# A change to a kernel

A Trainium2 kernel in Tile. Each change is traced through the code before it is run; then its result is given, and at the end why.

## The inputs

From the reference program:

~~~python
kernel_name = 'mk_sandwich_d1_jaxref_r4_06d1b7'
~~~

The reference program's inputs, by name, type and shape:

~~~text
L0_attn_x: float32 [8, 512, 256]
L0_attn_in_proj_w: float32 [1024, 256]
L0_attn_conv_w: float32 [512, 1, 4]
L0_attn_conv_b: float32 [512]
L0_attn_x_proj_w: float32 [33, 512]
L0_attn_dt_proj_w: float32 [512, 1]
L0_attn_dt_proj_b: float32 [512]
L0_attn_A_log: float32 [512, 16]
L0_attn_D: float32 [512]
L0_attn_out_proj_w: float32 [256, 512]
L0_ffn_Wq: float32 [16, 256, 64]
L0_ffn_Wk: float32 [16, 256, 64]
L0_ffn_Wv: float32 [16, 8, 256, 64]
L0_ffn_Wo: float32 [16, 8, 64, 256]
L0_ffn_Wsel_v: float32 [16, 8, 256]
L0_ffn_Wsel_o: float32 [16, 8, 256]
L0_ffn_ln1_g: float32 [256]
L0_ffn_ln1_b: float32 [256]
L0_ffn_ln2_g: float32 [256]
L0_ffn_ln2_b: float32 [256]
L0_ffn_W1: float32 [256, 1024]
L0_ffn_b1: float32 [1024]
L0_ffn_W2: float32 [1024, 256]
L0_ffn_b2: float32 [256]
~~~

## The kernel

This version passes the check below.

~~~python
import heapq
from contextlib import ExitStack
import concourse.bass as bass
import concourse.tile as tile
from concourse import mybir
from concourse._compat import with_exitstack
from concourse.masks import make_identity
F32 = mybir.dt.float32
AF = mybir.ActivationFunctionType
ALU = mybir.AluOpType
AX = mybir.AxisListType
PSUM = bass.MemoryType.PSUM
P = 128
B, S, D = 8, 512, 256
ND = D // P
NT = S // P
DI, NS, KC = 512, 16, 4
NC = DI // P
NG = 2
H, HP, E, F = 16, 64, 8, 1024
NF = F // P
NROT, BASE = 32, 10000.0
EPS = 1e-5
X0 = 6.5
S0 = 0.99849881774
FAR = 1e30
STEP = 9.6
MANUAL = {mybir.EngineType.PE, mybir.EngineType.DVE, mybir.EngineType.Activation, mybir.EngineType.Pool}
CW, CB, DTB, DD, AL = 0, 4, 5, 6, 7
NCH = AL + NS
class _Norm:
    def __init__(self, nc, const, pool):
        self.nc, self.pool = nc, pool
        self.power = const.tile([P, NT], F32, name="minus_half")
        nc.gpsimd.memset(self.power, -0.5)
    def __call__(self, out, rows):
        nc, n = self.nc, len(rows)
        st = self.pool.tile([P, n, 6], F32, tag="ln_st", name="ln_st")
        mv = self.pool.tile([P, n, 2], F32, tag="ln_mv", name="ln_mv")
        rs = self.pool.tile([P, n], F32, tag="ln_rs", name="ln_rs")
        for i, r in enumerate(rows):
            nc.vector.bn_stats(st[:, i, :], r)
            nc.vector.bn_aggr(mv[:, i, :], st[:, i, :])
            yield 0.7
        nc.vector.tensor_scalar(rs, mv[:, :, 1], EPS, None, ALU.add)
        nc.gpsimd.tensor_tensor(rs, rs, self.power[:, :n], ALU.pow)
        yield 2.2
        for i, r in enumerate(rows):
            nc.vector.tensor_scalar(
                out[:, i, :], r, mv[:, i, 0:1], rs[:, i : i + 1], ALU.subtract, ALU.mult
            )
            yield 0.7
class _Order:
    def __init__(self):
        self.now, self.n, self.queue = 0.0, 0, []
    def pe(self, us):
        self.now += us
    def after(self, us, do):
        heapq.heappush(self.queue, (self.now + us, self.n, do))
        self.n += 1
    def start(self, parts, us=0.0):
        def go():
            wait = next(parts, None)
            if wait is not None:
                self.after(wait, go)
        self.after(us, go)
    def run(self, until=None):
        while self.queue and (self.queue[0][0] <= self.now if until is None else not until()):
            at, _, do = heapq.heappop(self.queue)
            self.now = max(self.now, at)
            do()
@with_exitstack
def kernel_body(
    ctx: ExitStack,
    tc: tile.TileContext,
    x: bass.AP,
    m_in: bass.AP,
    m_chan: bass.AP,
    m_x: bass.AP,
    m_dt: bass.AP,
    m_out: bass.AP,
    wqk: bass.AP,
    wv: bass.AP,
    wo: bass.AP,
    wsel: bass.AP,
    w1: bass.AP,
    b1: bass.AP,
    w2: bass.AP,
    rows: bass.AP,
    rope: bass.AP,
    turn: bass.AP,
    out: bass.AP,
):
    nc = tc.nc
    const = ctx.enter_context(tc.tile_pool(name="const", bufs=1))
    small = ctx.enter_context(tc.tile_pool(name="small", bufs=4))
    ident = const.tile([P, P], F32, name="ident")
    make_identity(nc, ident)
    norm = _Norm(nc, const, small)
    args = (x, m_in, m_chan, m_x, m_dt, m_out, wqk, wv, wo, wsel, w1, b1, w2, rows, rope, turn)
    _layers(tc, ident, norm, *args, out)
def _layers(
    tc, ident, norm, x, m_in, m_chan, m_x, m_dt, m_out, wqk, wv, wo, wsel, w1, b1, w2, rows, rope,
    turn, out,
):
    nc = tc.nc
    with ExitStack() as ctx:
        pool = lambda name, bufs, **kw: ctx.enter_context(tc.tile_pool(name=name, bufs=bufs, **kw))
        const = pool("const1", 1)
        wpool = pool("weights", 2)
        seq = pool("seq", 2)
        big = pool("big", 6)
        half = pool("half", 5)
        work = pool("work", 2)
        one = pool("one", 1)
        step = pool("step", 2)
        small = pool("small1", 4)
        psum = pool("psum", 3, space=PSUM)
        psum_a = pool("psum_a", 1, space=PSUM)
        x1_d = [tc.dram_tile([P, NT, D], F32, name=f"x1_d_{b}") for b in range(B)]
        go_d = [tc.dram_tile([H * E, S], F32, name=f"go_d_{b}") for b in range(B)]
        bc_d = [tc.dram_tile([2 * NS + 1, S], F32, name=f"bc_d_{b}") for b in range(B)]
        wqk_d = [tc.dram_tile([P, 2, ND, P], F32, name=f"wqk_d_{i}") for i in range(H // 2)]
        chan = const.tile([P, NC, NCH], F32, name="chan")
        nc.sync.dma_start(out=chan, in_=m_chan)
        w_x = const.tile([P, NC, 2 * NS + 1], F32, name="w_x")
        nc.sync.dma_start(out=w_x, in_=m_x)
        w_dt = const.tile([P, NC], F32, name="w_dt")
        nc.sync.dma_start(out=w_dt, in_=m_dt.rearrange("o (m p) -> p (o m)", p=P))
        decay = const.tile([P, NC, NS], F32, name="decay")
        nc.scalar.activation(decay, chan[:, :, AL : AL + NS], AF.Exp)
        nc.vector.tensor_scalar(decay, decay, -1.0, None, ALU.mult)
        w_sel = const.tile([P, ND, 2 * H * E], F32, name="w_sel")
        nc.sync.dma_start(out=w_sel, in_=wsel)
        angle = const.tile([P, 2, 1, S], F32, name="angle")
        nc.sync.dma_start(out=angle[:, :, 0, :], in_=rope)
        half_turn = const.tile([P, P], F32, name="half_turn")
        nc.sync.dma_start(out=half_turn, in_=turn)
        b1_t = const.tile([P, NF], F32, name="b1_t")
        nc.sync.dma_start(out=b1_t, in_=b1)
        rows_t = const.tile([P, 5, D], F32, name="rows_t")
        nc.sync.dma_start(
            out=rows_t.rearrange("p r d -> p (r d)"), in_=rows.to_broadcast([P, 5 * D])
        )
        g1, o1, g2, o2, b2_t = (rows_t[:, i : i + 1, :].to_broadcast([P, NT, D]) for i in range(5))
        order = const.tile([P, E], F32, name="order")
        for e in range(E):
            nc.gpsimd.memset(order[:, e : e + 1], float(E - e))
        def scale_queries():
            for i in range(H // 2):
                w = wpool.tile([P, 2, ND, P], F32, tag="wqk", name=f"wqk_s_{i}")
                nc.sync.dma_start(out=w, in_=wqk[i])
                nc.vector.tensor_scalar(w[:, 0], w[:, 0], HP**-0.5, None, ALU.mult)
                nc.sync.dma_start(out=wqk_d[i], in_=w)
        def banks(name):
            return psum.tile([P, 2, S], F32, tag="mm", name=name)
        def to_features(to, frm, name):
            ps = banks(f"ps_tr_{name}")
            for c in range(ND):
                for t in range(NT):
                    nc.tensor.transpose(ps[:, c, bass.ts(t, P)], frm[:, t, bass.ts(c, P)], ident)
            nc.scalar.copy(to, ps)
        das = [const.tile([P, NG, S], F32, name=f"da_{i}") for i in range(2)]
        for da in das:
            nc.gpsimd.memset(da[:, :, 0:1], 0.0)
        n = NT * 2 * H
        state = {}
        order_of = _Order()
        pe, after = order_of.pe, order_of.after
        def mamba(b):
            xin = big.tile([P, NT, D], F32, tag="big", name=f"xin_{b}")
            nc.sync.dma_start(out=xin, in_=x[b].rearrange("(t p) d -> p t d", p=P))
            xn = big.tile([P, NT, D], F32, tag="big", name=f"xn_m_{b}")
            yield 0.1
            yield from norm(xn, [xin[:, t, :] for t in range(NT)])
            xt = one.tile([P, ND, S], F32, tag="xt_m", name=f"xt_m_{b}")
            to_features(xt, xn, f"m_{b}")
            pe(1.05)
            yield 1.5
            def project(m):
                w = wpool.tile([P, ND, 2 * P], F32, tag="w_m", name=f"w_in_{b}_{m}")
                nc.sync.dma_start(out=w, in_=m_in[:, :, m * P : (m + 2) * P])
                ps = banks(f"ps_in_{b}_{m}")
                for i in range(2):
                    for c in range(ND):
                        nc.tensor.matmul(
                            ps[:, i, :], lhsT=w[:, c, bass.ts(i, P)], rhs=xt[:, c, :],
                            start=(c == 0), stop=(c == ND - 1),
                        )
                pe(3.42)
                return ps
            xc = one.tile([P, NC, S], F32, tag="xc", name=f"xc_{b}")
            raw = []
            for m in range(0, NC, 2):
                ps = project(m)
                raw.append(big.tile([P, 2, S], F32, tag="big", name=f"raw_{b}_{m}"))
                nc.scalar.copy(raw[-1], ps)
                yield 1.5
            for m in range(NC):
                src, to = raw[m // 2][:, m % 2, :], xc[:, m, :]
                tap = lambda k: chan[:, m, CW + k : CW + k + 1]
                nc.vector.tensor_scalar(
                    to, src, tap(KC - 1), chan[:, m, CB : CB + 1], ALU.mult, ALU.add
                )
                for k in range(KC - 1):
                    yield 0.8
                    late = KC - 1 - k
                    nc.vector.scalar_tensor_tensor(
                        to[:, late:], src[:, : S - late], tap(k), to[:, late:], ALU.mult, ALU.add
                    )
                yield 0.8
            nc.scalar.activation(xc, xc, AF.Silu)
            yield 4.0
            px = banks(f"ps_x_{b}")
            for m in range(NC):
                nc.tensor.matmul(
                    px[: 2 * NS + 1, 0, :], lhsT=w_x[:, m, :], rhs=xc[:, m, :],
                    start=(m == 0), stop=(m == NC - 1),
                )
            pe(3.42)
            bcd = half.tile([2 * NS + 1, S], F32, tag="half", name=f"bcd_{b}")
            nc.scalar.copy(bcd, px[: 2 * NS + 1, 0, :])
            nc.sync.dma_start(out=bc_d[b], in_=bcd)
            row = half.tile([P, S], F32, tag="half", name=f"row_{b}")
            nc.sync.dma_start(
                out=row, in_=bc_d[b][2 * NS : 2 * NS + 1, :].to_broadcast([P, S])
            )
            yield 8.0
            dt = one.tile([P, NC, S], F32, tag="dt", name=f"dt_{b}")
            dtx = one.tile([P, NC, S], F32, tag="dtx", name=f"dtx_{b}")
            us, lns = [], []
            for m in range(0, NC, 2):
                u = big.tile([P, 2, S], F32, tag="big", name=f"u_{b}_{m}")
                for i in range(2):
                    v = dict(scale=w_dt[:, m + i : m + i + 1], bias=chan[:, m + i, DTB : DTB + 1])
                    nc.scalar.activation(u[:, i, :], row, AF.Abs, **v)
                    nc.scalar.activation(dt[:, m + i, :], row, AF.Relu, **v)
                    yield 1.4
                nc.scalar.activation(u, u, AF.Exp, scale=-1.0)
                us.append(u)
                yield 1.1
            for m in range(0, NC, 2):
                lns.append(big.tile([P, 2, S], F32, tag="big", name=f"ln_{b}_{m}"))
                nc.scalar.activation(lns[-1], us[m // 2], AF.Ln, bias=1.0)
            yield 2.5
            for m in range(0, NC, 2):
                two, u, ln = slice(m, m + 2), us[m // 2], lns[m // 2]
                w = big.tile([P, 2, S], F32, tag="big", name=f"w_{b}_{m}")
                nc.vector.tensor_scalar(w, u, 1.0, 1.0, ALU.add, ALU.subtract)
                yield 1.2
                nc.vector.tensor_tensor(u, u, w, ALU.subtract)
                yield 1.2
                nc.vector.tensor_tensor(ln, ln, u, ALU.add)
                yield 1.2
                nc.vector.tensor_tensor(dt[:, two], dt[:, two], ln, ALU.add)
                yield 1.2
                nc.vector.tensor_tensor(dtx[:, two], dt[:, two], xc[:, two], ALU.mult)
                yield 1.2
                for i in range(2):
                    nc.scalar.mul(xc[:, m + i, :], xc[:, m + i, :], chan[:, m + i, DD : DD + 1])
            def decays(k):
                g, m = k // NC * NG, k % NC
                for j in range(NG):
                    nc.scalar.activation(
                        das[k % 2][:, j, 1:S], dt[:, m, 1:S], AF.Exp,
                        scale=decay[:, m, g + j : g + j + 1],
                    )
            def add(k, h, j):
                nc.gpsimd.dma_start(out=xc[:, k % NC, :], in_=h[:, j, :], accum_op=ALU.add)
            scanning.add(b)
            steps = NS // NG * NC
            decays(0)
            hs = {}
            for k in range(steps):
                g, m = k // NC * NG, k % NC
                if m == 0:
                    bt = step.tile([P, NG, S], F32, tag="bt", name=f"bt_{b}_{g}")
                    ct = step.tile([P, NG, S], F32, tag="ct", name=f"ct_{b}_{g}")
                    for to, r in ((bt, g), (ct, NS + g)):
                        nc.sync.dma_start(
                            out=to.rearrange("p n s -> p (n s)"),
                            in_=bc_d[b][r : r + NG, :].rearrange("n s -> (n s)").unsqueeze(0)
                            .to_broadcast([P, NG * S]),
                        )
                h = hs[k] = step.tile([P, NG, S], F32, tag="h", bufs=4, name=f"h_{b}_{k}")
                nc.vector.tensor_tensor(
                    h, bt, dtx[:, m : m + 1, :].to_broadcast([P, NG, S]), ALU.mult
                )
                if k:
                    add(k - 1, hs[k - 1], 0)
                if k > 1:
                    add(k - 2, hs.pop(k - 2), 1)
                yield STEP * 0.3
                flat = h.rearrange("p n s -> p (n s)")
                nc.vector.tensor_tensor_scan(
                    flat, das[k % 2].rearrange("p n s -> p (n s)"), flat, 0.0, ALU.mult, ALU.add
                )
                if k + 1 < steps:
                    decays(k + 1)
                yield STEP * 0.4
                nc.vector.tensor_tensor(h, h, ct, ALU.mult)
                yield STEP * 0.3
            add(steps - 1, hs[steps - 1], 0)
            add(steps - 2, hs[steps - 2], 1)
            add(steps - 1, hs[steps - 1], 1)
            sz = []
            for m in range(0, NC, 2):
                ps = project(NC + m)
                sz.append(big.tile([P, 2, S], F32, tag="big", name=f"sz_{b}_{m}"))
                nc.scalar.activation(sz[-1], ps, AF.Silu)
                yield 1.5
            xin = big.tile([P, NT, D], F32, tag="big", name=f"xin_1_{b}")
            nc.sync.dma_start(out=xin, in_=x[b].rearrange("(t p) d -> p t d", p=P))
            yield 3.0
            for m in range(0, NC, 2):
                nc.vector.tensor_tensor(xc[:, m : m + 2], xc[:, m : m + 2], sz[m // 2], ALU.mult)
                yield 1.3
            w = []
            for m in range(0, NC, 2):
                w.append(wpool.tile([P, 2, D], F32, tag="w_m", name=f"w_out_{b}_{m}"))
                nc.sync.dma_start(out=w[-1], in_=m_out[:, m : m + 2, :])
            po = banks(f"ps_out_{b}").rearrange("p a (t d) -> p (a t) d", d=D)
            for t in range(NT):
                for m in range(NC):
                    nc.tensor.matmul(
                        po[:, t, :], lhsT=xc[:, m, bass.ts(t, P)], rhs=w[m // 2][:, m % 2, :],
                        start=(m == 0), stop=(m == NC - 1),
                    )
                pe(1.71)
                if t == 1:
                    yield 0.0
            x1 = big.tile([P, NT, D], F32, tag="big", name=f"x1_{b}")
            nc.scalar.copy(x1, po)
            yield 1.2
            yield from norm(x1, [x1[:, t, :] for t in range(NT)])
            nc.vector.tensor_tensor(x1, x1, xin, ALU.add)
            nc.sync.dma_start(out=x1_d[b], in_=x1)
            yield 1.3
            xn = big.tile([P, NT, D], F32, tag="big", name=f"xn_{b}")
            yield from norm(xn, [x1[:, t, :] for t in range(NT)])
            yield 0.5
            xt = seq.tile([P, ND, S], F32, tag="xt", name=f"xt_{b}")
            to_features(xt, xn, f"g_{b}")
            pe(1.05)
            yield 2.0
            key = big.tile([P, n, E], F32, tag="big", name=f"key_{b}")
            s = big.tile([P, n, E], F32, tag="big", name=f"s_{b}")
            ps = banks(f"ps_sel_{b}")
            for t in range(NT):
                for c in range(ND):
                    nc.tensor.matmul(
                        ps[:, t // 2, bass.ts(t % 2, 2 * H * E)], lhsT=xt[:, c, bass.ts(t, P)],
                        rhs=w_sel[:, c, :], start=(c == 0), stop=(c == ND - 1),
                    )
            pe(3.42)
            flat = ps.rearrange("p a (n e) -> p (a n) e", e=E)
            nc.vector.tensor_scalar(key, flat, X0, None, ALU.min)
            nc.scalar.activation(s, flat, AF.Exp, scale=-1.0)
            yield 1.5
            nc.vector.tensor_scalar(s, s, 1.0, None, ALU.add)
            yield 1.2
            gv = seq.tile([P, NT, H, E], F32, tag="gv", name=f"gv_{b}")
            gt = half.tile([P, NT, H, E], F32, tag="half", name=f"gt_{b}")
            which = "p (t g h) e -> p t g h e"
            for g, to in ((0, gv), (1, gt)):
                mine = lambda tile: tile.rearrange(which, t=NT, g=2)[:, :, g]
                sg, kg = mine(s), mine(key)
                nc.vector.reciprocal(sg, sg)
                yield 3.3
                a = half.tile([P, NT, H, E], F32, tag="half", name=f"a_{b}_{g}")
                nc.vector.tensor_scalar(a, sg, S0, 0.0, ALU.subtract, ALU.max)
                yield 0.7
                nc.vector.scalar_tensor_tensor(kg, a, 16.0, kg, ALU.mult, ALU.add)
                yield 0.7
                for k in range(2):
                    hit = half.tile([P, NT, H, E], F32, tag="half", name=f"hit_{b}_{g}_{k}")
                    top = small.tile([P, NT, H], F32, tag="top", bufs=1, name=f"top_{b}_{g}_{k}")
                    wide = top.unsqueeze(3).to_broadcast([P, NT, H, E])
                    nc.vector.tensor_reduce(top, kg, AX.X, ALU.max)
                    yield 0.7
                    nc.vector.tensor_tensor(hit, kg, wide, ALU.is_equal)
                    yield 0.7
                    nc.vector.tensor_tensor(
                        hit, hit, order.unsqueeze(1).unsqueeze(1).to_broadcast([P, NT, H, E]),
                        ALU.mult,
                    )
                    yield 0.7
                    nc.vector.tensor_reduce(top, hit, AX.X, ALU.max)
                    yield 0.7
                    nc.vector.tensor_tensor(hit, hit, wide, ALU.is_equal)
                    yield 0.7
                    if k == 0:
                        nc.vector.scalar_tensor_tensor(kg, hit, -FAR, kg, ALU.mult, ALU.add)
                        yield 0.7
                        nc.vector.tensor_tensor(to, sg, hit, ALU.mult)
                    else:
                        nc.vector.tensor_tensor(hit, sg, hit, ALU.mult)
                        yield 0.7
                        nc.vector.tensor_tensor(to, to, hit, ALU.add)
                    yield 0.7
                if g == 0:
                    state[b] = xt, gv
            yield 1.0
            ps = banks(f"ps_go_{b}")
            for t in range(NT):
                nc.tensor.transpose(
                    ps[:, 0, bass.ts(t, P)], gt[:, t].rearrange("p h e -> p (h e)"), ident
                )
            pe(0.6)
            go = half.tile([P, S], F32, tag="half", name=f"go_{b}")
            nc.scalar.copy(go, ps[:, 0, :])
            nc.sync.dma_start(out=go_d[b], in_=go)
            gated.add(b)
        class Pair:
            def __init__(self, b, pair):
                self.b, self.pair, self.id = b, pair, f"{b}_{pair}"
                self.xt, self.gv = state[b]
                self.p, self.og = {}, {}
            def project(self):
                w = wpool.tile([P, 2, ND, P], F32, tag="wqk", name=f"wqk_{self.id}")
                nc.sync.dma_start(out=w, in_=wqk_d[self.pair])
                ps = banks(f"ps_qk_{self.id}")
                for i in range(2):
                    for c in range(ND):
                        nc.tensor.matmul(
                            ps[:, i, :], lhsT=w[:, i, c, :], rhs=self.xt[:, c, :],
                            start=(c == 0), stop=(c == ND - 1),
                        )
                pe(3.42)
                self.sin = work.tile([P, 2, S], F32, tag="p", name=f"sin_{self.id}")
                nc.vector.tensor_tensor(
                    self.sin, ps, angle[:, 1].to_broadcast([P, 2, S]), ALU.mult
                )
                self.qk = one.tile([P, 2, S], F32, tag="qk", name=f"qk_{self.id}")
                nc.vector.tensor_tensor(
                    self.qk, ps, angle[:, 0].to_broadcast([P, 2, S]), ALU.mult
                )
            def rotate(self):
                pr = banks(f"ps_turn_{self.id}")
                for i in range(2):
                    nc.tensor.matmul(
                        pr[:, i, :], lhsT=half_turn, rhs=self.sin[:, i, :], start=True, stop=True
                    )
                pe(1.71)
                nc.vector.tensor_tensor(self.qk, self.qk, pr, ALU.add)
            def scores(self, t):
                if t == 0:
                    self.pt = one.tile([P, 2, NT, S], F32, tag="pt", name=f"pt_{self.id}")
                ps = banks(f"ps_s_{self.id}_{t}")
                for j in range(2):
                    feats = slice(j * HP, j * HP + HP)
                    nc.tensor.matmul(
                        ps[:, j, :], lhsT=self.qk[feats, 0, bass.ts(t, P)], rhs=self.qk[feats, 1, :],
                        start=True, stop=True,
                    )
                pe(1.13)
                low = small.tile([P, 2], F32, tag="low", name=f"low_{self.id}_{t}")
                nc.vector.tensor_reduce(low, ps, AX.X, ALU.max, negate=True)
                p = self.p[t] = work.tile([P, 2, S], F32, tag="p", name=f"p_{self.id}_{t}")
                total = small.tile([P, 2], F32, tag="total", name=f"total_{self.id}_{t}")
                def exponentials():
                    for j in range(2):
                        nc.scalar.activation(
                            p[:, j, :], ps[:, j, :], AF.Exp, bias=low[:, j : j + 1],
                            accum_out=total[:, j : j + 1],
                        )
                def scaled():
                    nc.vector.reciprocal(total, total)
                    for j in range(2):
                        nc.scalar.mul(p[:, j, :], p[:, j, :], total[:, j : j + 1])
                after(1.3, exponentials)
                after(3.4, scaled)
            def turn_over(self, t):
                pp = banks(f"ps_pt_{self.id}_{t}")
                for j in range(2):
                    for i in range(NT):
                        nc.tensor.transpose(
                            pp[:, j, bass.ts(i, P)], self.p[t][:, j, bass.ts(i, P)], ident
                        )
                pe(1.05)
                nc.scalar.copy(
                    self.pt[:, :, :, bass.ts(t, P)], pp.rearrange("p j (i q) -> p j i q", q=P)
                )
            def values(self, k):
                if k == 0:
                    self.v = one.tile([P, 2, NT, HP], F32, tag="v", name=f"v_{self.id}")
                j, t = k // 2, k % 2 * 2
                if t == 0:
                    self.wv = wpool.tile([P, ND, E * HP], F32, tag="wv", name=f"wv_{self.id}_{j}")
                    nc.sync.dma_start(out=self.wv, in_=wv[2 * self.pair + j])
                ps = banks(f"ps_v_{self.id}_{k}")
                for i in range(2):
                    for c in range(ND):
                        nc.tensor.matmul(
                            ps[:, i, :], lhsT=self.xt[:, c, bass.ts(t + i, P)],
                            rhs=self.wv[:, c, :], start=(c == 0), stop=(c == ND - 1),
                        )
                pe(3.42)
                ve = work.tile([P, 2, E, HP], F32, tag="ve", name=f"ve_{self.id}_{k}")
                gate = self.gv[:, t : t + 2, 2 * self.pair + j, :]
                nc.vector.tensor_tensor(
                    ve, ps.rearrange("p a (e i) -> p a e i", i=HP),
                    gate.unsqueeze(3).to_broadcast([P, 2, E, HP]), ALU.mult,
                )
                nc.gpsimd.tensor_tensor(ve[:, :, 0:4], ve[:, :, 0:4], ve[:, :, 4:8], ALU.add)
                nc.gpsimd.tensor_tensor(ve[:, :, 0:2], ve[:, :, 0:2], ve[:, :, 2:4], ALU.add)
                nc.gpsimd.tensor_tensor(
                    self.v[:, j, t : t + 2, :], ve[:, :, 0], ve[:, :, 1], ALU.add
                )
            def attend(self):
                po = banks(f"ps_o_{self.id}")
                for t in range(NT):
                    for j in range(2):
                        nc.tensor.matmul(
                            po[j * HP : j * HP + HP, 0, :], lhsT=self.v[:, j, t, :],
                            rhs=self.pt[:, j, t, :], start=(t == 0), stop=(t == NT - 1),
                        )
                pe(4.4)
                self.o = one.tile([P, 1, S], F32, tag="o", name=f"o_{self.id}")
                nc.scalar.copy(self.o, po[:, 0:1, :])
                after(0.8, lambda: self.weigh(0))
                after(2.0, lambda: self.weigh(1))
            def weigh(self, q):
                gb = wpool.tile([P, 2, S], F32, tag="gb", name=f"gb_{self.id}_{q}")
                for j in range(2):
                    r = (2 * self.pair + j) * E + 2 * q
                    nc.sync.dma_start(
                        out=gb[j * HP : j * HP + HP].rearrange("p e s -> p (e s)"),
                        in_=go_d[self.b][r : r + 2, :].rearrange("e s -> (e s)")
                        .unsqueeze(0).to_broadcast([HP, 2 * S]),
                    )
                og = self.og[q] = work.tile([P, 2, S], F32, tag="og", name=f"og_{self.id}_{q}")
                nc.vector.tensor_tensor(og, self.o.to_broadcast([P, 2, S]), gb, ALU.mult)
            def add_output(self, k):
                if self.pair == 0 and k == 0:
                    sums[self.b] = psum_a.tile([P, ND, S], F32, tag="sum", name=f"ps_a_{self.b}")
                pa, q, i = sums[self.b], k // 2, k % 2
                if i == 0:
                    w = self.wo = wpool.tile(
                        [P, 2, D], F32, tag="wo", bufs=3, name=f"wo_{self.id}_{q}"
                    )
                    for j in range(2):
                        nc.sync.dma_start(
                            out=w[j * HP : j * HP + HP],
                            in_=wo[2 * self.pair + j][:, q, :].rearrange("(i p) d -> p i d", i=2),
                        )
                for c in range(ND):
                    nc.tensor.matmul(
                        pa[:, c, :], lhsT=self.wo[:, i, bass.ts(c, P)], rhs=self.og[q][:, i, :],
                        start=(self.pair == 0 and k == 0),
                        stop=(self.pair == H // 2 - 1 and k == E - 1),
                    )
                pe(1.71)
                if i == 1 and q + 2 < E // 2:
                    self.weigh(q + 2)
        def feed_forward(b, pa):
            xt, _ = state.pop(b)
            acc = big.tile([P, ND, S], F32, tag="big", name=f"acc_{b}")
            nc.vector.tensor_tensor(acc, xt, pa, ALU.add)
            yield 2.0
            while b + 2 < B and b + 2 not in scanning:
                yield 2.0
            ps = banks(f"ps_acc_{b}")
            ps = ps.rearrange("p a (t d) -> p (a t) d", d=D)
            for t in range(NT):
                for c in range(ND):
                    nc.tensor.transpose(ps[:, t, bass.ts(c, P)], acc[:, c, bass.ts(t, P)], ident)
            pe(1.05)
            y = big.tile([P, NT, D], F32, tag="big", name=f"y_{b}")
            nc.scalar.copy(y, ps)
            yield 2.0
            slow = 2.0
            for wait in norm(y, [y[:, t, :] for t in range(NT)]):
                yield wait * slow
            nc.vector.tensor_tensor(y, y, g1, ALU.mult)
            yield 1.3 * slow
            nc.vector.tensor_tensor(y, y, o1, ALU.add)
            yield 1.3 * slow
            yt = big.tile([P, ND, S], F32, tag="big", name=f"yt_{b}")
            to_features(yt, y, f"f_{b}")
            pe(1.05)
            yield 2.0
            nc.vector.tensor_tensor(y, y, b2_t, ALU.add)
            for k in range(2):
                w = big.tile([P, ND, F // 2], F32, tag="big", name=f"w1_{b}_{k}")
                nc.sync.dma_start(out=w, in_=w1[:, :, k * F // 2 : (k + 1) * F // 2])
                hid = []
                for f in range(0, NF // 2, 2):
                    ps = banks(f"ps_f1_{b}_{k}_{f}")
                    h = big.tile([P, 2, S], F32, tag="big", name=f"hid_{b}_{k}_{f}")
                    for i in range(2):
                        at = k * NF // 2 + f + i
                        for c in range(ND):
                            nc.tensor.matmul(
                                ps[:, i, :], lhsT=w[:, c, bass.ts(f + i, P)], rhs=yt[:, c, :],
                                start=(c == 0), stop=(c == ND - 1),
                            )
                        pe(1.71)
                        nc.scalar.activation(
                            h[:, i, :], ps[:, i, :], AF.Relu, bias=b1_t[:, at : at + 1]
                        )
                    hid.append(h)
                    yield 6.0
                w = big.tile([P, NF // 2, D], F32, tag="big", name=f"w2_{b}_{k}")
                nc.sync.dma_start(out=w, in_=w2[:, k * NF // 2 : (k + 1) * NF // 2, :])
                ps = banks(f"ps_f2_{b}_{k}").rearrange("p a (t d) -> p (a t) d", d=D)
                for t in range(NT):
                    for f in range(NF // 2):
                        nc.tensor.matmul(
                            ps[:, t, :], lhsT=hid[f // 2][:, f % 2, bass.ts(t, P)], rhs=w[:, f, :],
                            start=(f == 0), stop=(f == NF // 2 - 1),
                        )
                    pe(1.71)
                    if t == 1:
                        yield 0.0
                nc.vector.tensor_tensor(y, y, ps, ALU.add)
                yield 6.0
            z = big.tile([P, NT, D], F32, tag="big", name=f"z_{b}")
            x1 = big.tile([P, NT, D], F32, tag="big", name=f"x1_f_{b}")
            nc.sync.dma_start(out=x1, in_=x1_d[b])
            for wait in norm(z, [y[:, t, :] for t in range(NT)]):
                yield wait * slow
            nc.vector.tensor_tensor(z, z, g2, ALU.mult)
            yield 1.3 * slow
            nc.vector.tensor_tensor(z, z, o2, ALU.add)
            yield 1.3 * slow
            for wait in norm(z, [z[:, t, :] for t in range(NT)]):
                yield wait * slow
            nc.vector.tensor_tensor(z, z, x1, ALU.add)
            nc.sync.dma_start(out=out[b].rearrange("(t p) d -> p t d", p=P), in_=z)
        sums, gated, scanning = {}, set(), set()
        def ahead(n):
            for part in (
                n.project, "v0", n.rotate, 0, 1, "s0", "v1", "s1", 2, 3, "t0", "s2", "v2", "t1",
                "s3", 4, 5, "v3", "t2", 6, "t3", 7,
            ):
                if isinstance(part, int):
                    if last:
                        last.add_output(part)
                elif isinstance(part, str):
                    {"v": n.values, "s": n.scores, "t": n.turn_over}[part[0]](int(part[1]))
                else:
                    part()
                order_of.run()
        last = None
        with tc.manual_schedule(engines=MANUAL):
            order_of.start(mamba(0))
            order_of.run(lambda: 0 in gated)
            scale_queries()
            for b in range(B):
                if b + 1 < B:
                    order_of.start(mamba(b + 1))
                for pair in range(H // 2):
                    now = Pair(b, pair)
                    ahead(now)
                    if pair == 0 and b:
                        order_of.start(feed_forward(b - 1, sums[b - 1]))
                    now.attend()
                    order_of.run()
                    last = now
                if b + 1 < B:
                    order_of.run(lambda: b + 1 in state)
            order_of.run(lambda: 1 in last.og)
            for k in range(E):
                last.add_output(k)
                order_of.run()
            order_of.start(feed_forward(B - 1, sums[B - 1]))
            order_of.run(lambda: not order_of.queue)
def _constants(np):
    half = NROT // 2
    inv = np.float32(BASE) ** (-np.arange(half, dtype=np.float32) / np.float32(half))
    ang = inv[:, None] * np.arange(S, dtype=np.float32)[None, :]
    cos, sin = np.ones((HP, S), np.float32), np.zeros((HP, S), np.float32)
    cos[:NROT] = np.tile(np.cos(ang), (2, 1))
    sin[:NROT] = np.tile(np.sin(ang), (2, 1))
    rope = np.stack([np.tile(cos, (2, 1)), np.tile(sin, (2, 1))], 1)
    turn = np.zeros((P, P), np.float32)
    for h in range(2):
        for i in range(half):
            a, b = h * HP + i, h * HP + half + i
            turn[b, a] = -1.0
            turn[a, b] = 1.0
    return rope, turn
def _laid_out(np, v):
    v = {k: np.asarray(a) for k, a in v.items()}
    m = {k[len("L0_attn_"):]: a for k, a in v.items() if k.startswith("L0_attn_")}
    f = {k[len("L0_ffn_"):]: a for k, a in v.items() if k.startswith("L0_ffn_")}
    def blocks(a):
        return np.moveaxis(a.reshape(-1, P, *a.shape[1:]), 0, 1)
    chan = np.concatenate(
        [m["conv_w"][:, 0, :]] + [m[k][:, None] for k in ("conv_b", "dt_proj_b", "D")] + [m["A_log"]], 1
    )
    x_rows = np.concatenate([m["x_proj_w"][1:], m["x_proj_w"][:1]], 0)
    qk = np.stack([f["Wq"], f["Wk"]], 0).reshape(2, H // 2, 2, ND, P, HP)
    qk = qk.transpose(1, 4, 0, 3, 2, 5).reshape(H // 2, P, 2, ND, P)
    wv = f["Wv"].reshape(H, E, ND, P, HP).transpose(0, 3, 2, 1, 4).reshape(H, P, ND, E * HP)
    wo = f["Wo"].reshape(H, E // 2, P, D).transpose(0, 2, 1, 3)
    sel = np.stack([f["Wsel_v"], f["Wsel_o"]], 0).reshape(2 * H * E, D)
    rope, turn = _constants(np)
    return {
        "x": m["x"],
        "m_in": blocks(m["in_proj_w"].T),
        "m_chan": blocks(chan),
        "m_x": blocks(x_rows.T),
        "m_dt": m["dt_proj_w"].reshape(1, DI),
        "m_out": blocks(m["out_proj_w"].T),
        "wqk": qk,
        "wv": wv,
        "wo": wo,
        "wsel": blocks(sel.T),
        "w1": blocks(f["W1"]),
        "b1": blocks(f["b1"]),
        "w2": blocks(f["W2"]),
        "rows": np.concatenate([f[k] for k in ("ln1_g", "ln1_b", "ln2_g", "ln2_b", "b2")])[None],
        "rope": rope,
        "turn": turn,
    }
def kernel(**inputs):
    import numpy as np
    import concourse.bacc as bacc
    from concourse.bass_utils import run_bass_kernel_spmd
    nc = bacc.Bacc("TRN2", target_bir_lowering=False, num_devices=1)
    arrays, args = {}, []
    for name, a in _laid_out(np, inputs).items():
        a = np.ascontiguousarray(a)
        arrays[f"in_{name}_dram"] = a
        dt = mybir.dt.from_np(a.dtype)
        args.append(nc.dram_tensor(f"in_{name}_dram", a.shape, dt, kind="ExternalInput").ap())
    args.append(nc.dram_tensor("out_dram", (B, S, D), F32, kind="ExternalOutput").ap())
    with tile.TileContext(nc) as tc:
        kernel_body(tc, *args)
    r = run_bass_kernel_spmd(nc, [arrays], core_ids=[0])
    return r.results[0]["out_dram"]
~~~

## The check

Each version is built for the chip and then run in the instruction-level simulator with its race detector on. The run must end, and the outputs must be finite and agree with the reference within bounds. A version can fail by a data race, a semaphore race, a deadlock, NaN or inf, wrong values, a read of memory that it has not written, or a refusal by the build. The simulator fills memory that was never written with NaN and refuses most reads of bytes that still belong to an earlier tile. Tile gives a tile its slot at its first write; tiles of one tag take their slots in the order in which the code first writes them, while other ready work may be reordered; a deadlock over slots is found when the kernel is built. The race detector takes semaphore waits and drains, with what follows from them, as order. Queue order serves between TensorE's matmuls and transposes, except in the row-tile case below; on another engine it does not order a compute instruction's write after an earlier compute instruction's read, whatever the distance. It also counts as data races, when nothing orders them, two engines on one PSUM bank and 32-partition quadrant, reads included; two matmuls from different row tiles of one tiling mode into one bank and quadrant; and two Pool instructions in which different Q7 cores both read or both write the same 16 partitions, the cores being counted from each operand's start partition. A wait on an engine's compute instruction covers its earlier compute instructions. Most reads of SBUF or PSUM bytes last written under another tensor's name are refused, padding included.

## Change 1, to the kernel above

~~~diff
--- before.py
+++ after.py
@@ -24,7 +24,7 @@
 X0 = 6.5
 S0 = 0.99849881774
 FAR = 1e30
-STEP = 9.6
+STEP, ALONE = 10.2, 4.8
 MANUAL = {mybir.EngineType.PE, mybir.EngineType.DVE, mybir.EngineType.Activation, mybir.EngineType.Pool}
 CW, CB, DTB, DD, AL = 0, 4, 5, 6, 7
 NCH = AL + NS
@@ -93,7 +93,7 @@
 ):
     nc = tc.nc
     const = ctx.enter_context(tc.tile_pool(name="const", bufs=1))
-    small = ctx.enter_context(tc.tile_pool(name="small", bufs=4))
+    small = ctx.enter_context(tc.tile_pool(name="small", bufs=3))
     ident = const.tile([P, P], F32, name="ident")
     make_identity(nc, ident)
     norm = _Norm(nc, const, small)
@@ -109,7 +109,7 @@
         const = pool("const1", 1)
         wpool = pool("weights", 2)
         seq = pool("seq", 2)
-        big = pool("big", 6)
+        big = pool("big", 7)
         half = pool("half", 5)
         work = pool("work", 2)
         one = pool("one", 1)
@@ -138,11 +138,11 @@
         nc.sync.dma_start(out=half_turn, in_=turn)
         b1_t = const.tile([P, NF], F32, name="b1_t")
         nc.sync.dma_start(out=b1_t, in_=b1)
-        rows_t = const.tile([P, 5, D], F32, name="rows_t")
+        rows_t = const.tile([P, 4, D], F32, name="rows_t")
         nc.sync.dma_start(
-            out=rows_t.rearrange("p r d -> p (r d)"), in_=rows.to_broadcast([P, 5 * D])
+            out=rows_t.rearrange("p r d -> p (r d)"), in_=rows[:, : 4 * D].to_broadcast([P, 4 * D])
         )
-        g1, o1, g2, o2, b2_t = (rows_t[:, i : i + 1, :].to_broadcast([P, NT, D]) for i in range(5))
+        g1, o1, g2, o2 = (rows_t[:, i : i + 1, :].to_broadcast([P, NT, D]) for i in range(4))
         order = const.tile([P, E], F32, name="order")
         for e in range(E):
             nc.gpsimd.memset(order[:, e : e + 1], float(E - e))
@@ -171,6 +171,7 @@
             xin = big.tile([P, NT, D], F32, tag="big", name=f"xin_{b}")
             nc.sync.dma_start(out=xin, in_=x[b].rearrange("(t p) d -> p t d", p=P))
             xn = big.tile([P, NT, D], F32, tag="big", name=f"xn_m_{b}")
+            step_us = STEP if b else ALONE
             yield 0.1
             yield from norm(xn, [xin[:, t, :] for t in range(NT)])
             xt = one.tile([P, ND, S], F32, tag="xt_m", name=f"xt_m_{b}")
@@ -245,11 +246,12 @@
             yield 2.5
             for m in range(0, NC, 2):
                 two, u, ln = slice(m, m + 2), us[m // 2], lns[m // 2]
-                w = big.tile([P, 2, S], F32, tag="big", name=f"w_{b}_{m}")
-                nc.vector.tensor_scalar(w, u, 1.0, 1.0, ALU.add, ALU.subtract)
-                yield 1.2
-                nc.vector.tensor_tensor(u, u, w, ALU.subtract)
-                yield 1.2
+                for i in range(2):
+                    w = half.tile([P, S], F32, tag="half", name=f"w_{b}_{m + i}")
+                    nc.vector.tensor_scalar(w, u[:, i, :], 1.0, 1.0, ALU.add, ALU.subtract)
+                    yield 0.6
+                    nc.vector.tensor_tensor(u[:, i, :], u[:, i, :], w, ALU.subtract)
+                    yield 0.7
                 nc.vector.tensor_tensor(ln, ln, u, ALU.add)
                 yield 1.2
                 nc.vector.tensor_tensor(dt[:, two], dt[:, two], ln, ALU.add)
@@ -290,19 +292,21 @@
                     add(k - 1, hs[k - 1], 0)
                 if k > 1:
                     add(k - 2, hs.pop(k - 2), 1)
-                yield STEP * 0.3
+                yield step_us * 0.3
                 flat = h.rearrange("p n s -> p (n s)")
                 nc.vector.tensor_tensor_scan(
                     flat, das[k % 2].rearrange("p n s -> p (n s)"), flat, 0.0, ALU.mult, ALU.add
                 )
                 if k + 1 < steps:
                     decays(k + 1)
-                yield STEP * 0.4
+                yield step_us * 0.4
                 nc.vector.tensor_tensor(h, h, ct, ALU.mult)
-                yield STEP * 0.3
+                yield step_us * 0.3
             add(steps - 1, hs[steps - 1], 0)
             add(steps - 2, hs[steps - 2], 1)
             add(steps - 1, hs[steps - 1], 1)
+            while b >= 2 and b - 2 not in finished:
+                yield 2.0
             sz = []
             for m in range(0, NC, 2):
                 ps = project(NC + m)
@@ -329,6 +333,8 @@
                 pe(1.71)
                 if t == 1:
                     yield 0.0
+            if b + 1 < B:
+                order_of.start(mamba(b + 1), 1.0)
             x1 = big.tile([P, NT, D], F32, tag="big", name=f"x1_{b}")
             nc.scalar.copy(x1, po)
             yield 1.2
@@ -537,7 +543,7 @@
                 pa, q, i = sums[self.b], k // 2, k % 2
                 if i == 0:
                     w = self.wo = wpool.tile(
-                        [P, 2, D], F32, tag="wo", bufs=3, name=f"wo_{self.id}_{q}"
+                        [P, 2, D], F32, tag="wo", name=f"wo_{self.id}_{q}"
                     )
                     for j in range(2):
                         nc.sync.dma_start(
@@ -580,7 +586,9 @@
             to_features(yt, y, f"f_{b}")
             pe(1.05)
             yield 2.0
-            nc.vector.tensor_tensor(y, y, b2_t, ALU.add)
+            b2 = half.tile([P, 1, D], F32, tag="half", name=f"b2_{b}")
+            nc.sync.dma_start(out=b2[:, 0, :], in_=rows[:, 4 * D :].to_broadcast([P, D]))
+            nc.vector.tensor_tensor(y, y, b2.to_broadcast([P, NT, D]), ALU.add)
             for k in range(2):
                 w = big.tile([P, ND, F // 2], F32, tag="big", name=f"w1_{b}_{k}")
                 nc.sync.dma_start(out=w, in_=w1[:, :, k * F // 2 : (k + 1) * F // 2])
@@ -628,7 +636,8 @@
                 yield wait * slow
             nc.vector.tensor_tensor(z, z, x1, ALU.add)
             nc.sync.dma_start(out=out[b].rearrange("(t p) d -> p t d", p=P), in_=z)
-        sums, gated, scanning = {}, set(), set()
+            finished.add(b)
+        sums, gated, scanning, finished = {}, set(), set(), set()
         def ahead(n):
             for part in (
                 n.project, "v0", n.rotate, 0, 1, "s0", "v1", "s1", 2, 3, "t0", "s2", "v2", "t1",
@@ -645,16 +654,15 @@
         last = None
         with tc.manual_schedule(engines=MANUAL):
             order_of.start(mamba(0))
-            order_of.run(lambda: 0 in gated)
+            order_of.run(lambda: 0 in state)
             scale_queries()
             for b in range(B):
-                if b + 1 < B:
-                    order_of.start(mamba(b + 1))
                 for pair in range(H // 2):
                     now = Pair(b, pair)
                     ahead(now)
                     if pair == 0 and b:
                         order_of.start(feed_forward(b - 1, sums[b - 1]))
+                    order_of.run(lambda: b in gated)
                     now.attend()
                     order_of.run()
                     last = now
~~~

### Trace

1. The diff in order.
- `STEP, ALONE = 10.2, 4.8`: simulated microseconds only.
- `small` (tags ln_st, ln_mv, ln_rs) goes from 4 to 3 slots; `big` goes from 6 to 7.
- `rows_t` loses its fifth row; `b2_t` goes.
- `step_us` picks the pace in the scan.
- `w_{b}_{m}` moves from tag big to two `half` tiles [P, S].
- A wait on `finished` stands before `sz`.
- `mamba(b + 1)` starts inside `mamba(b)` after the `po` loop.
- Tag `wo` goes from 3 to 2 slots.
- `b2` becomes a `half` tile loaded in `feed_forward`.
- `finished.add(b)` is new.
- The first run ends at `0 in state`; `run(lambda: b in gated)` precedes `attend`.

2. Space, in bytes per partition after the change, with small tiles rounded up to 32.
- const: 512+32 = 544. const1: 384+544+32+256+2048+4096+512+32+4096+32+8192 = 20224.
- weights: 4096 (wqk) + 4096 (w_m) + 8192 (wv) + 8192 (gb) + 4096 (wo) = 28672. seq: 12288.
- big: 7×4096 = 28672. half: 10240. work: 24576.
- one: 4096+8192×3+4096+16384+2048+2048 = 53248. step: 32768. small1: 512. small: 3×160 = 480.
- The sum is 212224. The Trainium skill (SBUF) gives 224 KiB less 16 KiB of descriptor scratch, about 208 KiB. It fits with about 600 bytes; the old sum was 211360.

3. `rows[:, : 4 * D]` is [1, 1024] into 4×256 elements; indices 0..3 give g1, o1, g2, o2. `rows[:, 4 * D :]` is [1, 256], the `b2` row in `_laid_out`. It goes to `b2[:, 0, :]`, [P, 256], all of the tile, before the `tensor_tensor` reads it as [P, NT, D]. The writer precedes the reader under its own name.

4. The split of `w`: for i = 0, 1 the DVE computes `(u+1)-1` into [P, S], then subtracts it from `u[:, i, :]`. After both trips `ln + u` reads the whole of `u`, corrected in both halves. Values are those of before.

5. Can the Python waits loop for ever? `feed_forward(b)` spins until `b + 2` is in `scanning`; `mamba(b+2)` spins until `b` is in `finished`, but only after `scanning.add`. So mamba(2) enters its scan, ff(0) goes on and finishes, then mamba(2) passes. `mamba(2)` is started by mamba(1) after `po`, and mamba(0), mamba(1) have no wait. For b = 6 and 7 the first condition is false. ff(5) needs mamba(7) scanning, which mamba(6) starts; mamba(6) needs ff(4), started at pair 0 of b = 5. The chain has no cycle.

6. Is `state` good when `run(lambda: 0 in state)` returns? It is set after g = 0 has both k trips, so `gv` is fully traced and `xt` too. `go_d[b]` is read only in `weigh`, queued by `attend`, which now follows `b in gated`; its write precedes its reads. `scale_queries` still traces before the first `Pair.project`.

7. Tag `big`: can more than 7 be live, with one engine's order making the eighth wait on a later release?
- Tail of mamba(b+1) after `po`: x1 and xin_1, then x1 and xn, then key and s: two.
- Head of mamba(b+2): xin and xn, raw ×2, u ×2 with ln ×2: four at most, `w` having left the tag.
- ff(b), started once state[b+1] exists, holds only acc before its wait: one. Total at most 2+4+1 = 7.
- Past the wait the head is in its scan with none. ff holds y, yt, w1, two hid: five; then y, yt, two hid, w2: five. Even with key and s that is at most 7.
- sz ×2 plus xin_1 come after ff(b) finished and before mamba(b+3) starts.
- Last trip: ff(6) has no wait, but only key and s of mamba(7) could stand beside it: at most 7 again.
The bound is never passed.

8. Tag `half`, five slots: the tail needs a and hit, or gt and hit, or gt and go: two. The head needs bcd and row, later row or one `w`: two. `b2` comes only after the head scans. Four at most.

9. `small` with 3: each running norm holds one of each tag. Tail, head and ff are at most three generators, and each runs one norm at a time. Three slots suffice.

10. The one-slot tags xt_m, xc, dt, dtx: mamba(b+1) starts after the last `po` matmul, which is the last reader of xc, and `project(NC+m)` has read xt_m. The two w_out tiles of `w_m` live across `yield 0.0`, yet the next mamba's `project` cannot be traced in between, since the start follows the loop. For `seq`, xt_{b+2} is written after ff(b) finished, so only two live; gv_b was last read before main reached b+1.

11. PSUM: mm takes 3×2 banks and sum 2, all 8. Tiles held over a yield are `po`, `ps_f2`, and score tiles until `exponentials`. While `po` of mamba(b+1) is open, ff(b-1) is finished and the next head not started. While `ps_f2` is open, one pending score and one transient tile make three. `sum`, one slot: ff(b-1) is queued at delay 0, so its `acc` read is traced by the `run` calls around `attend`, before `add_output(0)` of the new sequence.

12. `wo` with 2: `self.wo` is written at i = 0 and read at i = 0 and 1, so only one is live plus one prefetch. The timings of `p`, `og` and `total` still hold on the first pair: after s0, v1 adds 3.42 against 3.4 before t0, and after s3, v3 adds 3.42 before t3. The inserted run only lets queued work go sooner.

13. Weighing: no operand changes engine or memory kind, and each new tile is written before it is read. The riskiest point is the `big` count with three generators abreast. The line `while b >= 2 and b - 2 not in finished`, with the wait on `scanning`, holds it at 7 or fewer. The next is space, with about 600 bytes spare. No fault was found; a pass is forecast.

Verdict before the run: it passes the check (chance of passing: 84 in 100).

### Result

The version passed the check.

## Why change 1 passed

A near version produced NaN or inf:

~~~text
NonfiniteError: go_d_0_111 has 65536 nan elements, 100%
~~~

From that version to this one:

~~~diff
--- before.py
+++ after.py
@@ -663,4 +663,5 @@
                     if pair == 0 and b:
                         order_of.start(feed_forward(b - 1, sums[b - 1]))
+                    order_of.run(lambda: b in gated)
                     now.attend()
                     order_of.run()
~~~

The easiest place to break is the new early stop, `order_of.run(lambda: 0 in state)`. `state[b]` is set after g = 0, with the g = 1 gates still untraced. What remains up to the write of `go_d[b]` takes 18 resumptions: 3 yields before the k loop, 7 for each k, and `yield 1.0`.

`after` counts from `self.now`, so a generator whose event falls due after a `pe` jump normally moves one step per `order_of.run()`. On the first pair of batch 0, `last` is None. `ahead` then has 14 parts that call `pe`, so about 14 steps are traced although their 27.53 us exceed the waits' 15.5 us.

In the near version `attend` then queues `weigh(0)`, traced about two steps later, before `nc.sync.dma_start(out=go_d[b], in_=go)`. The DMA reads DRAM that nothing has written. The message fits: it names `go_d_0`, all NaN; it does not name the reading instruction, but in the code only `weigh` reads `go_d`.

`order_of.run(lambda: b in gated)` traces the write first. The deciding rule, that the read must be traced after its write, comes from the code; the NaN fill is the check's. For batch 0 the original kernel was protected by `order_of.run(lambda: 0 in gated)`.

The trace in hindsight. The forecast was right. Step 6 decided it: "queued by `attend`, which now follows `b in gated`" names the line whose absence gives the NaN. It did not count the resumptions, so it did not show that the line is needed for batch 0. Step 13 ranked the `big` count and the spare bytes as the main risks; the near version shows the gate order was a live one too. The recounts hold: 212224 bytes against about 212,800, old sum 211360, `big` at 7 or fewer, `half` at four or fewer. The pass settles the doubts over space and slots for this build. It settles nothing about the chip.

To carry over. When a change lets a consumer start at an earlier flag than the one set after a DRAM write, check that the write is traced before the read, counting generator resumptions per `run` call and not only the sum of the waits.
